# A change to a kernel

A Trainium2 kernel in raw Bass for eight cores. Each change is traced through the code before it is run; then its result is given, and at the end why.

## The inputs

From the reference program:

~~~python
kernel_name = 'mk_recurrent_d2_jaxref_r8_1193d6'
~~~

The reference program's inputs, by name, type and shape, before any split over the cores:

~~~text
L0_attn_x: float32 [2, 1024, 128]
L0_attn_wq: float32 [128, 128]
L0_attn_wk: float32 [128, 128]
L0_attn_wv: float32 [128, 128]
L0_attn_wo: float32 [128, 128]
L0_ffn_w_gate: float32 [352, 128]
L0_ffn_w_up: float32 [352, 128]
L0_ffn_w_down: float32 [128, 352]
L1_attn_w_qkvb: float32 [3088, 128]
L1_attn_w_o: float32 [128, 1024]
L1_attn_ln_g: float32 [128]
L1_attn_ln_b: float32 [128]
L1_ffn_Wr: float32 [128, 4]
L1_ffn_br: float32 [4]
L1_ffn_W1: float32 [4, 128, 512]
L1_ffn_b1: float32 [4, 512]
L1_ffn_W2: float32 [4, 512, 128]
L1_ffn_b2: float32 [4, 128]
~~~

## The kernel

This version passes the check below. Parts that the changes do not touch are left out, as marked.

~~~python
import concourse.bass as bass
from concourse import mybir
from contextlib import ExitStack
CORES = 8
P = 128
SEQS, SEQ, D = 2, 1024, 128
BLOCKS = SEQ // P
HALF = SEQ // 2
HB = BLOCKS // 2
CHUNKS = 4
CHUNK_TILES = [[(i, t) for i in (2 * n, 2 * n + 1) for t in range(SEQS)] for n in range(CHUNKS)]
DVE_TILES = (2, 0, 0, 0)
HEADS, DH = 16, 64
HD = HEADS * DH
FF0 = 352
BLK = 16
EXPERTS, FF1, TOPK = 4, 512, 2
FT = FF1 // P
NF = EXPERTS * FT
SMALL = HEADS + EXPERTS
NB = 3 * HD + SMALL
EPS = 1e-5
SCALE0 = float(D) ** -0.5
SCALE1 = float(DH) ** -0.5
def recurrent_d2_kernel(nc, x, w_attn0, w_gate_up, w_down, rope, w_qkvb, w_o, rows, w1, b1, w2, b2, out):
# ... lines 26 to 28 left out
    X_AX = mybir.AxisListType.X
    STEP = 2.0 ** 22 - 4.0
    ctx = ExitStack()
    with ctx:
# ... lines 33 to 44 left out
        ROPE = XN_ROPE[:, 2 * SEQ:4 * SEQ].rearrange("p (m s) -> p m s", m=2)
        KC, KS = KCS[:, 0, :, :], KCS[:, 1, :, :]
        PR, PT = PRT[:, 0, :, :], PRT[:, 1, :, :]
        WA = sb("WA", [P, 6, D])
        WVO = sb("WVO", [P, D])
        WGU_ALL = sb("WGU", [P, 2 * 3 * D])
        WGU = WGU_ALL[:, :].rearrange("p (n c k) -> p n c k", n=2, c=3)
        WD = sb("WD", [P, FF0])
        WGUT = sb("WGUT", [P, 2, FF0])
        WDT = sb("WDT", [P, 3, D])
        WB = sb("WB", [P, NB])
# ... lines 56 to 63 left out
        lower = sb("lower", [P, EXPERTS, EXPERTS])
# ... lines 65 to 71 left out
        QP = sb("QP", [P, 2, 2, SEQS, P])
        QR = sb("QR", [P, 2, SEQS, P])
# ... lines 74 to 78 left out
        q_x = quant_buffers("q_x", SEQS * D)
        q_w = quant_buffers("q_w", 2 * 3 * D)
        q_d = quant_buffers("q_d", FF0)
        q_h = quant_buffers("q_h", 2 * FF0)
        smax = sb("smax", [P, SEQS, 2])
        nmax = sb("nmax", [P, SEQS])
        rsum = sb("rsum", [P, SEQS, 2])
        rall = sb("rall", [P, SEQS])
        rinv = sb("rinv", [P, SEQS])
        AT = sb("AT", [P, SEQS, P])
        tg = sb("tg", [P, SEQS, FF0])
        sg = sb("sg", [P, SEQS, FF0])
# ... lines 91 to 100 left out
        tb = sb("tb", [P, SEQS, HEADS])
        sig = sb("sig", [P, SEQS, HEADS])
        nlg = sb("nlg", [P, SEQS, EXPERTS])
        nlmax = sb("nlmax", [P, SEQS])
        lexp = sb("lexp", [P, SEQS, EXPERTS])
        gt = sb("gt", [P, SEQS, EXPERTS, EXPERTS])
        eq = sb("eq", [P, SEQS, EXPERTS, EXPERTS])
        rank = sb("rank", [P, SEQS, EXPERTS])
        wsel = sb("wsel", [P, SEQS, EXPERTS])
        wsum = sb("wsum", [P, SEQS])
        gw = sb("gw", [P, SEQS, EXPERTS])
# ... lines 112 to 115 left out
        rs = sb("rs", [P, 4, HEADS])
        rr = sb("rr", [P, 4, HEADS])
        dots = sb("dots", [P, 4, HEADS])
        nd = sb("nd", [P, 4, HEADS])
        zz = sb("zz", [P, 3, HEADS])
        rz = sb("rz", [P, 3, HEADS])
        cc = sb("cc", [P, 10, HEADS])
        OX = sb("OX", [P, HD])
        OV = WB[:, 0:2 * HD].rearrange("p (t c) -> p t c", t=SEQS)
        OT = XNT
        hT = sb("hT", [P, 8, SEQS * P])
        mo = sb("mo", [P, 2, SEQS, D])
        tm = sb("tm", [P, SEQS, D])
        gm = sb("gm", [P, SEQS, D])
# ... lines 130 to 138 left out
        HH = pb("HH", [P, 1024])
        YY = pb("YY", [P, 1024])
        XT_SLOTS = (R0[:, 0:512], R0[:, 512:1024], R1[:, 0:512], R1[:, 512:1024])
        K_SLOTS = (HH[:, 512:1024], YY[:, 0:512], R0[:, 0:512], R0[:, 512:1024])
        S_SLOTS = (R1, HH)
        HQ_SLOTS = (YY[:, 512:1024], R0[:, 512:1024])
        GU_SLOTS = (YY, R0)
        QK_SLOTS = (R1, R0, HH, R1)
        V_SLOTS = (YY, R0)
        DOWN = (YY[:, 0:D], HH[:, 512:512 + D])
# ... lines 149 to 154 left out
        x_in = [sem(f"x_in{n}") for n in range(CHUNKS)]
        wgu_in, wd_in, wa_in = sem("wgu_in"), sem("wd_in"), sem("wa_in")
# ... lines 157 to 159 left out
        ident_zeroed, const_ready = sem("ident_zeroed"), sem("const_ready")
# ... lines 161 to 164 left out
        wvo_done, wvo_ready = sem("wvo_done"), sem("wvo_ready")
        q_done, q_prod, qr_ready = sem("q_done"), sem("q_prod"), sem("qr_ready")
        k_done, kc_ready, ks_ready = sem("k_done"), sem("kc_ready"), sem("ks_ready")
        xq_ready, xqT_done, xqT_copied = sem("xq_ready"), sem("xqT_done"), sem("xqT_copied")
        x_scaled, x_sized, w_scaled, w_sized = sem("x_scaled"), sem("x_sized"), sem("w_scaled"), sem("w_sized")
        h_scaled, h_sized = sem("h_scaled"), sem("h_sized")
        d_scaled, d_sized = sem("d_scaled"), sem("d_sized")
        x_rounded, w_inverse, w_rounded = sem("x_rounded"), sem("w_inverse"), sem("w_rounded")
# ... lines 173 to 175 left out
        scores_done, nmax_ready, p_ready = sem("scores_done"), sem("nmax_ready"), sem("p_ready")
        pT_done, pT_copied = sem("pT_done"), sem("pT_copied")
        at_done, at_copied, s_done = sem("at_done"), sem("at_copied"), sem("s_done")
        gu_done, gate_tanh, h_read, hq_ready = sem("gu_done"), sem("gate_tanh"), sem("h_read"), sem("hq_ready")
# ... lines 180 to 182 left out
        small_done, beta_tanh, logits_read = sem("small_done"), sem("beta_tanh"), sem("logits_read")
        logits_ready, lexp_ready, gates_ready = sem("logits_ready"), sem("lexp_ready"), sem("gates_ready")
        qk_done, qk_relu, qk_exp, feat_ready = sem("qk_done"), sem("qk_relu"), sem("qk_exp"), sem("feat_ready")
        prod_ready = sem("prod_ready")
        v_done = sem("v_done")
        o0_ready, v1_read, o1_ready = sem("o0_ready"), sem("v1_read"), sem("o1_ready")
        oT_done, oT_copied, wo_done = sem("oT_done"), sem("oT_copied"), sem("wo_done")
        mlp1_done, hT_ready, mlp2_done = sem("mlp1_done"), sem("hT_ready"), sem("mlp2_done")
# ... lines 191 to 220 left out
        def _(pool):
# ... lines 222 to 231 left out
            def chunk_rstd(n):
                cols = slice(4 * n, 4 * n + 4)
                pool.wait_ge(var_ready, n + 1)
# ... lines 235 to 251 stand in the diff
            by_block(q_d, 3, WD[:, :], FF0 // BLK).then_inc(d_scaled, 1)
            pool.wait_ge(d_rounded, 1)
            by_block(q_d, 1, WD[:, :], FF0 // BLK).then_inc(wd_quant, 1)
            for t in range(SEQS):
                pool.wait_ge(var1_ready, t + 1)
                gp.tensor_tensor(rstd1[:, t:t + 1], ve1[:, t:t + 1], minus_half[:, 0:1], ALU.pow).then_inc(rstd1_ready, 1)
            def product(n, f0, f1):
# ... lines 259 to 267 stand in the diff
            for t in range(SEQS):
                rstd_out(t)
        @block.scalar
        def _(act):
            sc = nc.scalar
            for n in (1, 3):
                act.dma_start(X[:, 2 * n:2 * n + 2, :, :], x[:, 2 * n:2 * n + 2, :, :]).then_inc(x_in[n], 16)
            act.dma_start(WA[:, :, :], w_attn0).then_inc(wa_in, 16)
# ... lines 276 to 284 stand in the diff
            def copy_xnT(n):
                act.wait_ge(xnT_done, n + 1)
                sc.activation(XNT[:, :, 2 * n:2 * n + 2, :], XT_SLOTS[n].rearrange("p (t i k) -> p t i k", t=SEQS, i=2),
                              ACT.Copy).then_inc(xnT_ready, 1)
            def size(q, src, b0, width):
                return sc.activation(q[4][:, b0:b0 + width], src, ACT.Abs, scale=STEP)
            def size_weights():
                act.wait_ge(w_scaled, 1)
                size(q_w, WGU_ALL[:, :], 0, 2 * 3 * D).then_inc(w_sized, 1)
            def size_w_down():
                act.wait_ge(d_scaled, 1)
                size(q_d, WD[:, :], 0, FF0).then_inc(d_sized, 1)
# ... lines 297 to 317 stand in the diff
            size_w_down()
            copy_wguT(0, 0)
            copy_wguT(1, 1)
            def gate(t):
                act.wait_ge(gu_done, t + 1)
                sc.activation(tg[:, t, :], GU_SLOTS[t][:, 0:FF0], ACT.Tanh, scale=0.5).then_inc(gate_tanh, 1)
            def exp_scores(t, h):
                act.wait_ge(nmax_ready, t + 1)
                sc.activation(PR[:, t, h * HALF:h * HALF + HALF], S_SLOTS[t][:, h * 512:h * 512 + 512], ACT.Exp,
                              bias=nmax[:, t:t + 1], scale=SCALE0, accum_out=rsum[:, t, h:h + 1]).then_inc(p_ready, 1)
            def copy_pT(t):
                act.wait_ge(pT_done, 2 * t + 1)
                sc.activation(PT[:, t, 0:HALF], S_SLOTS[t][:, 0:512], ACT.Copy).then_inc(pT_copied, 1)
# ... lines 331 to 333 left out
            def copy_pT1(t):
                act.wait_ge(pT_done, 2 * t + 2)
                sc.activation(PT[:, t, HALF:SEQ], S_SLOTS[t][:, 512:1024], ACT.Copy).then_inc(pT_copied, 1)
            def copy_hidden(t):
                act.wait_ge(hqT_done, t + 1)
                sc.activation(hqT[:, 0:2, t, :], HQ_SLOTS[t][:, 0:2 * P].rearrange("p (c k) -> p c k", c=2), ACT.Copy).then_inc(hqT_copied, 1)
                sc.activation(hqT[0:96, 2, t, :], HQ_SLOTS[t][0:96, 2 * P:3 * P], ACT.Copy).then_inc(hqT_copied, 1)
            def tanh_down(t):
                act.wait_ge(down_done, t + 1)
                sc.activation(td[:, t, :], DOWN[t], ACT.Tanh, scale=0.5).then_inc(down_tanh, 1)
            def copy_x1T(t):
                act.wait_ge(x1T_done, t + 1)
                sc.activation(x1T[:, t, :], X1T_SLOTS[t], ACT.Copy).then_inc(x1T_ready, 1)
# ... lines 347 to 371 stand in the diff
            def exp(n):
# ... lines 373 to 381 stand in the diff
            act.wait_ge(small_done, 1)
            sc.activation(tb[:, :, :], SM[:, :, 0:HEADS], ACT.Tanh, scale=0.5).then_inc(beta_tanh, 1)
# ... lines 384 to 389 left out
            def copy_oT(t, half):
                act.wait_ge(oT_done, 2 * t + half + 1)
                sc.activation(OT[:, t, 4 * half:4 * half + 4, :].rearrange("p c k -> p (c k)"),
                              OT_SLOTS[t][:, half * 512:half * 512 + 512], ACT.Copy).then_inc(oT_copied, 1)
            for f in range(NF):
                act.wait_ge(mlp1_done, f + 1)
                if f >= 8:
                    act.wait_ge(mlp2_done, f // FT - 1)
                sc.activation(hT[:, f % 8, :], H[f], ACT.Gelu, bias=B1[:, f:f + 1]).then_inc(hT_ready, 1)
            act.wait_ge(gwT_done, 1)
# ... lines 400 to 410 stand in the diff
            steps = [0]
            def mark(ins):
                steps[0] += 1
                ins.then_inc(dve_step, 1)
                return steps[0]
            def need(step):
                dve.wait_ge(dve_step, step)
            def link(ins):
                need(mark(ins))
            def blocks(ap):
                return ap.rearrange("p (n k) -> p n k", k=BLK)
            def one_statistic(col):
                return v.bn_stats(st[:, col, :], X[:, col // 2, col % 2, :])
            def statistics(n):
                dve.wait_ge(x_in[n], 16)
                for col in range(4 * n, 4 * n + 4):
                    last = one_statistic(col)
                return mark(last)
            def moments(n, step):
# ... lines 430 to 436 stand in the diff
                cols = slice(4 * n, 4 * n + 4)
                v.scalar_tensor_tensor(nmr[:, cols], mv[:, cols, 0], -1.0, rstd[:, cols], ALU.mult, ALU.mult).then_inc(nmr_ready, 1)
                for i, t in CHUNK_TILES[n][:DVE_TILES[n]]:
                    col = 2 * i + t
                    v.tensor_scalar(XN[:, i, t, :], X[:, i, t, :], mv[:, col, 0:1], rstd[:, col:col + 1],
                                    ALU.subtract, ALU.mult).then_inc(xn_dve, 1)
            def block_max(q, src, b):
                return v.tensor_reduce(q[0][:, b], blocks(src), axis=X_AX, op=ALU.max, apply_absolute_value=True)
            def block_scale(q, b):
                return v.tensor_scalar(q[1][:, b], q[0][:, b], 1.0 / 6.0, 1e-12, ALU.mult, ALU.max)
            def block_inverse(q, b):
                return v.reciprocal(q[3][:, b], q[1][:, b])
            def times(q, part, dst, src, b):
                n = b.stop - b.start
# ... lines 451 to 495 stand in the diff
                dve.wait_ge(k_done, n + 1)
                dve.wait_ge(rope_in[n // 2], 16)
                return v.tensor_tensor(dst[:, :, chunk(n)], by_seq(K_SLOTS[n]),
                                       ROPE[:, table, chunk(n)].unsqueeze(1).broadcast_to([P, SEQS, 2 * P]), ALU.mult)
            def cosine(n):
# ... lines 501 to 529 stand in the diff
                return mark(v.tensor_reduce(smax[:, t, h:h + 1], S_SLOTS[t][:, h * 512:h * 512 + 512], axis=X_AX, op=ALU.max))
            def row_max(t, step):
                need(step)
                v.tensor_scalar(nmax[:, t:t + 1], smax[:, t, 0:1], smax[:, t, 1:2], -SCALE0, ALU.max, ALU.mult).then_inc(nmax_ready, 1)
# ... lines 534 to 541 stand in the diff
            def times_up(t):
                v.tensor_tensor(sg[:, t, :], sg[:, t, :], GU_SLOTS[t][:, 512:512 + FF0], ALU.mult).then_inc(h_read, 1)
            nb = FF0 // BLK
            b, e = [slice(t * nb, t * nb + nb) for t in range(SEQS)], [slice(t * FF0, t * FF0 + FF0) for t in range(SEQS)]
            def half_scales(t):
                ins = v.tensor_scalar(q_h[2][:, b[t]], q_h[0][:, b[t]], 1.0 / 6.0, 2e-12, ALU.mult, ALU.max)
                step = mark(ins)
                v.tensor_scalar(q_h[1][:, b[t]], q_h[0][:, b[t]], 0.5 / 6.0, 1e-12, ALU.mult, ALU.max)
# ... lines 550 to 589 stand in the diff
            def attention_gated(t):
# ... lines 591 to 594 left out
            def variance(t):
# ... lines 596 to 598 left out
                v.tensor_scalar(ve1[:, t:t + 1], mv1[:, t, 1:2], EPS, None, ALU.add).then_inc(var1_ready, 1)
            def normalise1(t):
# ... lines 601 to 621 stand in the diff
            residual(1)
            variance(1)
            normalise1(1)
            def features(n):
                dve.wait_ge(qk_exp, n + 1)
                v.scalar_tensor_tensor(F[:, n, :], QK_SLOTS[n][:, :], 0.0, EX[:, n, :], ALU.max, ALU.add).then_inc(feat_ready, 1)
            def sum_features(n):
                dve.wait_ge(feat_ready, n + 1)
                return mark(v.tensor_reduce(fs[:, n, :], by_head(F[:, n, :]), axis=X_AX, op=ALU.add))
            def dot(n, k):
                dve.wait_ge(prod_ready, k)
                return mark(v.tensor_reduce(dots[:, n, :], by_head(PD[:, n, :]), axis=X_AX, op=ALU.add))
# ... lines 634 to 641 stand in the diff
            dve.wait_ge(beta_tanh, 1)
# ... lines 643 to 720 stand in the diff
            def weigh_expert(ex):
                for t in range(SEQS):
                    y = Y[ex][:, t * D:(t + 1) * D]
                    ins = v.scalar_tensor_tensor(mo[:, ex % 2, t, :], y, gw[:, t, ex:ex + 1], mo[:, (ex + 1) % 2, t, :],
# ... lines 725 to 734 left out
            def attended(t):
                dve.wait_ge(wo_done, t + 1)
                return mark(v.tensor_tensor(y1[:, t, :], WO_SLOTS[t], x1n[:, t, :], ALU.add))
            def statistic2(t):
                return mark(v.bn_stats(st2[:, t, :], y1[:, t, :]))
            def moments2(t):
                return mark(v.bn_aggr(mv2[:, t, :], st2[:, t, :]))
            def variance2(t):
                v.tensor_scalar(ve2[:, t:t + 1], mv2[:, t, 1:2], EPS, None, ALU.add).then_inc(var2_ready, 1)
            def centred(t):
                return mark(v.scalar_tensor_tensor(yn[:, t, :], y1[:, t, :], mv2[:, t, 0:1], gscale[:, t, :], ALU.subtract, ALU.mult))
            def result(t):
# ... lines 747 to 761 stand in the diff
            ky = attended(1)
            need(ky)
            ky = statistic2(1)
# ... lines 765 to 773 left out
        def _(pe):
# ... lines 775 to 779 left out
            def transpose_xn(n):
                for tile in range(4):
# ... lines 782 to 787 left out
                    last = tr(XT_SLOTS[n][:, (2 * t + i) * P:(2 * t + i + 1) * P], XN[:, 2 * n + i, t, :], ident[:, :])
                last.then_inc(xnT_done, 1)
            def keys(n):
                pe.wait_ge(xnT_ready, n + 1)
# ... lines 792 to 822 stand in the diff
                    w = min(P, FF0 - c * P)
                    last = tr(YY[:, n * 512 + c * P:n * 512 + c * P + w], WGU[0:w, n, c, :], ident[0:w, 0:w])
                last.then_inc(wguT_done, 1)
            def gate_up(t):
                for n in range(2):
# ... lines 828 to 842 stand in the diff
                for i in range(HB):
# ... lines 844 to 855 stand in the diff
            def transpose_hidden(t):
                pe.wait_ge(hq_ready, t + 1)
                for n in range(3):
                    w = min(P, FF0 - n * P)
                    last = tr(HQ_SLOTS[t][0:w, n * P:(n + 1) * P], sg[:, t, n * P:n * P + w], ident[:, :])
# ... lines 861 to 867 left out
            def transpose_x1n(t):
                pe.wait_ge(x1n_ready, t + 1)
                tr(X1T_SLOTS[t], x1n[:, t, :], ident[:, :]).then_inc(x1T_done, 1)
            def transpose_w_down():
                pe.wait_ge(wd_quant, 1)
                pe.wait_ge(h_read, 1)
                for c in range(3):
                    w = min(P, FF0 - c * P)
                    last = tr(YY[0:w, (c + 1) * D:(c + 2) * D], WD[:, c * P:c * P + w], ident[:, :])
# ... lines 877 to 911 stand in the diff
            pe.wait_ge(feat_ready, 2)
# ... lines 913 to 918 stand in the diff
# ... lines 919 to 934 left out
            def moe(f0, f1):
                for f in range(f0, f1):
                    if f < NF:
# ... lines 938 to 980 stand in the diff
# ... lines 981 to 1003 left out
    for core in range(CORES):
# ... lines 1005 to 1015 left out
~~~

## The check

Each version is built for the chip and then run in the instruction-level simulator with its race detector on. The run must end, and the outputs must be finite and agree with the reference within bounds. A version can fail by a data race, a semaphore race, a deadlock, NaN or inf, wrong values, a read of memory that it has not written, or a refusal by the build. The simulator fills memory that was never written with NaN and refuses most reads of bytes that still belong to an earlier tile.

## Change 1, to the kernel above

~~~diff
--- before.py
+++ after.py
@@ -235,17 +235,17 @@
                 gp.tensor_tensor(rstd[:, cols], ve[:, cols], minus_half[:, :], ALU.pow).then_inc(rstd_ready, 1)
             for n in range(CHUNKS):
                 chunk_rstd(n)
-            pool.wait_ge(q_prod, 1)
-            gp.tensor_tensor(QR[:, 0, :, :], QP[:, 0, 0, :, :], QP[:, 0, 1, :, :], ALU.add).then_inc(qr_ready, 1)
-            pool.wait_ge(q_prod, 3)
-            gp.tensor_tensor(QR[:, 1, :, :], QP[:, 1, 0, :, :], QP[:, 1, 1, :, :], ALU.subtract).then_inc(qr_ready, 1)
             def by_block(q, part, a, n):
                 return gp.tensor_tensor(a.rearrange("p (n k) -> p n k", k=BLK), a.rearrange("p (n k) -> p n k", k=BLK),
                                         q[part][:, 0:n].unsqueeze(2).broadcast_to([P, n, BLK]), ALU.mult)
             pool.wait_ge(x_rounded, 1)
             by_block(q_x, 1, xq[:, :], SEQS * D // BLK).then_inc(xq_ready, 1)
+            pool.wait_ge(q_prod, 1)
+            gp.tensor_tensor(QR[:, 0, :, :], QP[:, 0, 0, :, :], QP[:, 0, 1, :, :], ALU.add).then_inc(qr_ready, 1)
             pool.wait_ge(w_inverse, 1)
             by_block(q_w, 3, WGU_ALL[:, :], 2 * 3 * D // BLK).then_inc(w_scaled, 1)
+            pool.wait_ge(q_prod, 3)
+            gp.tensor_tensor(QR[:, 1, :, :], QP[:, 1, 0, :, :], QP[:, 1, 1, :, :], ALU.subtract).then_inc(qr_ready, 1)
             pool.wait_ge(w_rounded, 1)
             by_block(q_w, 1, WGU_ALL[:, :], 2 * 3 * D // BLK).then_inc(wgu_quant, 1)
             pool.wait_ge(d_inverse, 1)
@@ -259,9 +259,9 @@
                 pool.wait_ge(feat_ready, max(f0, f1) + 1)
                 gp.tensor_tensor(PD[:, n, :], F[:, f0, :], F[:, f1, :], ALU.mult).then_inc(prod_ready, 1)
             product(0, 0, 1)
+            product(2, 2, 3)
             product(1, 1, 2)
             product(3, 1, 3)
-            product(2, 2, 3)
             def rstd_out(t):
                 pool.wait_ge(var2_ready, t + 1)
                 gp.tensor_tensor(rstd2[:, t:t + 1], ve2[:, t:t + 1], minus_half[:, 0:1], ALU.pow).then_inc(rstd2_ready, 1)
@@ -276,9 +276,9 @@
             act.dma_start(ROPE[:, :, HALF:SEQ], rope[:, :, HALF:SEQ]).then_inc(rope_in[1], 16)
             act.wait_ge(const_ready, 1)
             sc.activation(table[:, :], minus_half[:, 0:1], ACT.Exp)
-            def normalise(n):
+            def normalise(n, first, last):
                 act.wait_ge(nmr_ready, n + 1)
-                for i, t in CHUNK_TILES[n][DVE_TILES[n]:]:
+                for i, t in CHUNK_TILES[n][first:last]:
                     col = 2 * i + t
                     sc.activation(XN[:, i, t, :], X[:, i, t, :], ACT.Identity, bias=nmr[:, col:col + 1],
                                   scale=rstd[:, col:col + 1]).then_inc(xn_act, 1)
@@ -297,21 +297,22 @@
             def size_hidden(t):
                 act.wait_ge(h_scaled, t + 1)
                 size(q_h, sg[:, t, :], t * FF0, FF0).then_inc(h_sized, 1)
-            normalise(0)
+            normalise(0, DVE_TILES[0], 4)
             copy_xnT(0)
-            normalise(1)
+            normalise(1, 0, 1)
             act.wait_ge(x_scaled, 1)
             size(q_x, xq[:, :], 0, SEQS * D).then_inc(x_sized, 1)
-            copy_xnT(1)
-            normalise(2)
-            copy_xnT(2)
-            normalise(3)
-            copy_xnT(3)
+            normalise(1, 1, 4)
             act.wait_ge(wvo_done, 1)
             sc.activation(WVO[:, :], YY[:, 896:1024], ACT.Copy).then_inc(wvo_ready, 1)
-            size_weights()
+            normalise(2, 0, 4)
+            copy_xnT(1)
+            copy_xnT(2)
+            normalise(3, 0, 4)
             act.wait_ge(xqT_done, 1)
             sc.activation(xqT[:, :, :].rearrange("p t k -> p (t k)"), YY[:, 512:768], ACT.Copy).then_inc(xqT_copied, 1)
+            copy_xnT(3)
+            size_weights()
             def copy_wguT(k, n):
                 act.wait_ge(wguT_done, k + 1)
                 sc.activation(WGUT[:, n, :], YY[:, n * 512:n * 512 + FF0], ACT.Copy).then_inc(wguT_copied, 1)
@@ -347,25 +348,25 @@
             gate(0)
             exp_scores(0, 0)
             exp_scores(0, 1)
+            gate(1)
+            exp_scores(1, 0)
             size_hidden(0)
-            gate(1)
+            exp_scores(1, 1)
             copy_pT(0)
             copy_pT1(0)
             act.wait_ge(wdT_done, 1)
             sc.activation(WDT[:, 0:2, :].rearrange("p c d -> p (c d)"), YY[:, D:3 * D], ACT.Copy).then_inc(wdT_copied, 1)
             sc.activation(WDT[0:96, 2, :], YY[0:96, 3 * D:4 * D], ACT.Copy).then_inc(wdT_copied, 1)
-            exp_scores(1, 0)
-            exp_scores(1, 1)
+            copy_pT(1)
+            size_hidden(1)
             copy_hidden(0)
             copy_at(0)
-            size_hidden(1)
+            copy_pT1(1)
             tanh_down(0)
-            copy_pT(1)
-            copy_pT1(1)
+            copy_hidden(1)
             copy_at(1)
+            tanh_down(1)
             copy_x1T(0)
-            copy_hidden(1)
-            tanh_down(1)
             def relu(n):
                 act.wait_ge(qk_done, n + 1)
                 sc.activation(EX[:, n, :], QK_SLOTS[n][:, :], ACT.Relu, scale=-1.0).then_inc(qk_relu, 1)
@@ -373,9 +374,9 @@
                 act.wait_ge(qk_relu, n + 1)
                 sc.activation(EX[:, n, :], EX[:, n, :], ACT.Exp, scale=-1.0).then_inc(qk_exp, 1)
             relu(0)
+            copy_x1T(1)
             exp(0)
             relu(1)
-            copy_x1T(1)
             exp(1)
             relu(2)
             exp(2)
@@ -400,11 +401,12 @@
             sc.activation(gwT[:, :, :], by_seq(HH[0:EXPERTS, 0:256]), ACT.Copy).then_inc(gwT_copied, 1)
             act.wait_ge(bias_done, 1)
             sc.activation(mo[:, 1, :, :], by_seq(HH[:, 512:768]), ACT.Copy).then_inc(bias_copied, 1)
-            for t in range(SEQS):
-                for half in range(2):
-                    copy_oT(t, half)
+            copy_oT(0, 0)
+            copy_oT(0, 1)
+            copy_oT(1, 0)
             act.wait_ge(moe_summed, 1)
             sc.activation(tm[:, :, :], mo[:, 1, :, :], ACT.Tanh).then_inc(moe_tanh, 1)
+            copy_oT(1, 1)
         @block.vector
         def _(dve):
             v = nc.vector
@@ -430,7 +432,9 @@
                 need(step)
                 for col in range(4 * n, 4 * n + 4):
                     last = v.bn_aggr(mv[:, col, :], st[:, col, :])
-                link(last)
+                return mark(last)
+            def spread(n, step):
+                need(step)
                 v.tensor_scalar(ve[:, 4 * n:4 * n + 4], mv[:, 4 * n:4 * n + 4, 1], EPS, None, ALU.add).then_inc(var_ready, 1)
             def normalise(n):
                 dve.wait_ge(rstd_ready, n + 1)
@@ -451,45 +455,53 @@
                 return v.tensor_tensor(blocks(dst), blocks(src), q[part][:, b].unsqueeze(2).broadcast_to([P, n, BLK]), ALU.mult)
             def rounded(q, a, e):
                 return v.scalar_tensor_tensor(a, q[4][:, e], 1.5 * STEP, a, ALU.max, ALU.subtract)
-            moments(0, statistics(0))
-            moments(1, statistics(1))
+            spread(0, moments(0, statistics(0)))
+            k = moments(1, statistics(1))
             normalise(0)
+            spread(1, k)
             own, a = XN[:, 0, :, :].rearrange("p t d -> p (t d)"), xq[:, :]
             b, e = slice(0, SEQS * D // BLK), slice(0, SEQS * D)
+            wgu, bw, ew = WGU_ALL[:, :], slice(0, 2 * 3 * D // BLK), slice(0, 2 * 3 * D)
+            wd, bd, ed = WD[:, :], slice(0, FF0 // BLK), slice(0, FF0)
             dve.wait_ge(xn_dve, 2)
             k = mark(block_max(q_x, own, b))
             dve.wait_ge(x_in[2], 16)
             one_statistic(8)
             need(k)
             k = mark(block_scale(q_x, b))
+            one_statistic(9)
+            need(k)
+            k = mark(block_inverse(q_x, b))
+            one_statistic(10)
             normalise(1)
             need(k)
-            k = mark(block_inverse(q_x, b))
-            one_statistic(9)
-            one_statistic(10)
-            s2 = mark(one_statistic(11))
-            need(k)
             times(q_x, 3, a, own, b).then_inc(x_scaled, 1)
-            moments(2, s2)
-            dve.wait_ge(x_in[3], 16)
-            for col in (12, 13, 14):
-                one_statistic(col)
-            s3 = mark(one_statistic(15))
-            normalise(2)
-            moments(3, s3)
+            s2 = moments(2, mark(one_statistic(11)))
+            spread(2, s2)
             dve.wait_ge(x_sized, 1)
             k = mark(rounded(q_x, a, e))
+            s3 = moments(3, statistics(3))
+            normalise(2)
+            spread(3, s3)
+            need(k)
+            rounded(q_x, a, e).then_inc(x_rounded, 1)
+            dve.wait_ge(wgu_in, 16)
+            kw = mark(block_max(q_w, wgu, bw))
             dve.wait_ge(q_done, 1)
             dve.wait_ge(rope_in[0], 16)
             Q = HH[:, 0:512].rearrange("p (m t k) -> p m t k", m=2, t=SEQS)
+            def swapped(m):
+                v.tensor_tensor(QP[:, 1, m, :, :], Q[:, m, :, :], ROPE[:, 1 - m, 0:P].unsqueeze(1).broadcast_to([P, SEQS, P]),
+                                ALU.mult).then_inc(q_prod, 1)
             v.tensor_tensor(QP[:, 0, :, :, :], Q, ROPE[:, :, 0:P].unsqueeze(2).broadcast_to([P, 2, SEQS, P]),
                             ALU.mult).then_inc(q_prod, 1)
-            for m in range(2):
-                v.tensor_tensor(QP[:, 1, m, :, :], Q[:, m, :, :], ROPE[:, 1 - m, 0:P].unsqueeze(1).broadcast_to([P, SEQS, P]),
-                                ALU.mult).then_inc(q_prod, 1)
             normalise(3)
-            need(k)
-            rounded(q_x, a, e).then_inc(x_rounded, 1)
+            need(kw)
+            kw = mark(block_scale(q_w, bw))
+            swapped(0)
+            need(kw)
+            block_inverse(q_w, bw).then_inc(w_inverse, 1)
+            swapped(1)
             def chunk(n):
                 return slice(2 * n * P, 2 * n * P + 2 * P)
             def roped(n, table, dst):
@@ -501,29 +513,23 @@
                 roped(n, 0, KC).then_inc(kc_ready, 1)
             def sine(n):
                 roped(n, 1, KS).then_inc(ks_ready, 1)
-            wgu, bw, ew = WGU_ALL[:, :], slice(0, 2 * 3 * D // BLK), slice(0, 2 * 3 * D)
-            wd, bd, ed = WD[:, :], slice(0, FF0 // BLK), slice(0, FF0)
-            dve.wait_ge(wgu_in, 16)
-            need(mark(block_max(q_w, wgu, bw)))
-            need(mark(block_scale(q_w, bw)))
-            block_inverse(q_w, bw).then_inc(w_inverse, 1)
             cosine(0)
-            sine(0)
-            cosine(1)
-            sine(1)
             dve.wait_ge(wd_in, 16)
             kd = mark(block_max(q_d, wd, bd))
+            cosine(1)
+            sine(0)
+            sine(1)
             dve.wait_ge(w_sized, 1)
             kw = mark(rounded(q_w, wgu, ew))
             need(kd)
             kd = mark(block_scale(q_d, bd))
             need(kw)
             rounded(q_w, wgu, ew).then_inc(w_rounded, 1)
+            cosine(2)
+            cosine(3)
             need(kd)
             block_inverse(q_d, bd).then_inc(d_inverse, 1)
-            cosine(2)
             sine(2)
-            cosine(3)
             sine(3)
             def half_max(t, h):
                 dve.wait_ge(scores_done, ((1, 3), (2, 4))[t][h])
@@ -534,8 +540,11 @@
             half_max(0, 0)
             half_max(1, 0)
             dve.wait_ge(d_sized, 1)
-            need(mark(rounded(q_d, wd, ed)))
+            kd = mark(rounded(q_d, wd, ed))
+            km = half_max(0, 1)
+            need(kd)
             rounded(q_d, wd, ed).then_inc(d_rounded, 1)
+            row_max(0, km)
             def silu(t):
                 dve.wait_ge(gate_tanh, t + 1)
                 return mark(v.scalar_tensor_tensor(sg[:, t, :], tg[:, t, :], 1.0, GU_SLOTS[t][:, 0:FF0], ALU.add, ALU.mult))
@@ -550,40 +559,46 @@
                 return step
             def half_inverse(t):
                 return v.reciprocal(q_h[3][:, b[t]], q_h[2][:, b[t]])
-            ks = silu(0)
-            km = half_max(0, 1)
+            need(silu(0))
+            times_up(0)
+            dve.wait_ge(h_read, 1)
+            need(mark(block_max(q_h, sg[:, 0, :], b[0])))
+            k0 = half_scales(0)
+            km = half_max(1, 1)
+            need(k0)
+            k0 = mark(half_inverse(0))
+            row_max(1, km)
+            need(k0)
+            times(q_h, 3, sg[:, 0, :], sg[:, 0, :], b[0]).then_inc(h_scaled, 1)
+            ks = silu(1)
+            dve.wait_ge(p_ready, 2)
+            kr = mark(v.tensor_tensor(rall[:, 0:1], rsum[:, 0, 0:1], rsum[:, 0, 1:2], ALU.add))
             need(ks)
-            times_up(0)
-            row_max(0, km)
-            dve.wait_ge(h_read, 1)
-            link(block_max(q_h, sg[:, 0, :], b[0]))
-            k0 = half_scales(0)
-            need(k0)
-            link(half_inverse(0))
-            times(q_h, 3, sg[:, 0, :], sg[:, 0, :], b[0]).then_inc(h_scaled, 1)
+            times_up(1)
             dve.wait_ge(h_sized, 1)
             k0 = mark(rounded(q_h, sg[:, 0, :], e[0]))
-            km = half_max(1, 1)
+            dve.wait_ge(h_read, 2)
+            k1 = mark(block_max(q_h, sg[:, 1, :], b[1]))
             need(k0)
             k0 = mark(rounded(q_h, sg[:, 0, :], e[0]))
-            row_max(1, km)
+            need(k1)
+            k1 = half_scales(1)
+            need(k1)
+            k1 = mark(half_inverse(1))
             need(k0)
             times(q_h, 1, sg[:, 0, :], sg[:, 0, :], b[0]).then_inc(hq_ready, 1)
-            need(silu(1))
-            times_up(1)
-            dve.wait_ge(h_read, 2)
-            link(block_max(q_h, sg[:, 1, :], b[1]))
-            k1 = half_scales(1)
-            dve.wait_ge(p_ready, 2)
-            kr = mark(v.tensor_tensor(rall[:, 0:1], rsum[:, 0, 0:1], rsum[:, 0, 1:2], ALU.add))
-            need(k1)
-            k1 = mark(half_inverse(1))
-            need(kr)
-            kr = mark(v.reciprocal(rinv[:, 0:1], rall[:, 0:1]))
             need(k1)
             times(q_h, 3, sg[:, 1, :], sg[:, 1, :], b[1]).then_inc(h_scaled, 1)
+            need(kr)
+            k0 = mark(v.reciprocal(rinv[:, 0:1], rall[:, 0:1]))
+            dve.wait_ge(p_ready, 4)
+            kr = mark(v.tensor_tensor(rall[:, 1:2], rsum[:, 1, 0:1], rsum[:, 1, 1:2], ALU.add))
+            need(kr)
+            kr = mark(v.reciprocal(rinv[:, 1:2], rall[:, 1:2]))
             dve.wait_ge(h_sized, 2)
-            k1 = mark(rounded(q_h, sg[:, 1, :], e[1]))
+            need(mark(rounded(q_h, sg[:, 1, :], e[1])))
+            need(mark(rounded(q_h, sg[:, 1, :], e[1])))
+            times(q_h, 1, sg[:, 1, :], sg[:, 1, :], b[1]).then_inc(hq_ready, 1)
             def ffn_gated(t):
                 dve.wait_ge(down_tanh, t + 1)
                 return mark(v.scalar_tensor_tensor(g0[:, t, :], td[:, t, :], 1.0, DOWN[t], ALU.add, ALU.mult))
@@ -601,21 +616,12 @@
                 dve.wait_ge(rstd1_ready, t + 1)
                 v.tensor_scalar(x1n[:, t, :], x1[:, t, :], mv1[:, t, 0:1], rstd1[:, t:t + 1], ALU.subtract,
                                 ALU.mult).then_inc(x1n_ready, 1)
-            k0 = ffn_gated(0)
+            need(ffn_gated(0))
             need(k0)
-            need(kr)
             need(attention_gated(0))
             residual(0)
             variance(0)
-            dve.wait_ge(p_ready, 4)
-            kr = mark(v.tensor_tensor(rall[:, 1:2], rsum[:, 1, 0:1], rsum[:, 1, 1:2], ALU.add))
-            need(k1)
-            k1 = mark(rounded(q_h, sg[:, 1, :], e[1]))
             normalise1(0)
-            need(kr)
-            kr = mark(v.reciprocal(rinv[:, 1:2], rall[:, 1:2]))
-            need(k1)
-            times(q_h, 1, sg[:, 1, :], sg[:, 1, :], b[1]).then_inc(hq_ready, 1)
             need(ffn_gated(1))
             need(kr)
             need(attention_gated(1))
@@ -634,8 +640,10 @@
             def weigh(dst, values, coef):
                 return v.tensor_tensor(by_head(dst), by_head(values),
                                        cc[:, coef, :].unsqueeze(2).broadcast_to([P, HEADS, DH]), ALU.mult)
+            full = [P, SEQS, EXPERTS, EXPERTS]
+            other = nlg[:, :, :].unsqueeze(2).broadcast_to(full)
+            theirs = nlg[:, :, :].unsqueeze(3).broadcast_to(full)
             features(0)
-            s0 = sum_features(0)
             features(1)
             s1 = sum_features(1)
             dve.wait_ge(small_done, 1)
@@ -643,78 +651,77 @@
             dve.wait_ge(rows_in, 16)
             v.scalar_tensor_tensor(nlg[:, :, :], SM[:, :, HEADS:SMALL], -1.0, ROWS[:, 2 * D:].unsqueeze(1).broadcast_to([P, SEQS, EXPERTS]),
                                    ALU.mult, ALU.subtract).then_inc(logits_read, 1)
+            features(2)
             dve.wait_ge(logits_read, 1)
             v.tensor_reduce(nlmax[:, :], nlg[:, :, :], axis=X_AX, op=ALU.min).then_inc(logits_ready, 1)
-            features(2)
-            full = [P, SEQS, EXPERTS, EXPERTS]
-            other = nlg[:, :, :].unsqueeze(2).broadcast_to(full)
-            theirs = nlg[:, :, :].unsqueeze(3).broadcast_to(full)
+            dve.wait_ge(const_ready, 6)
+            k = mark(v.tensor_tensor(eq[:, :, :, :], other, theirs, ALU.is_equal))
+            v.tensor_tensor(gt[:, :, :, :], other, theirs, ALU.is_lt)
+            kb = mark(v.tensor_scalar(sig[:, :, :], tb[:, :, :], 0.5, 0.5, ALU.mult, ALU.add))
+            need(k)
+            k = mark(v.tensor_tensor(eq[:, :, :, :], eq[:, :, :, :], lower[:, :, :].unsqueeze(1).broadcast_to(full), ALU.mult))
             features(3)
+            need(k)
+            k = mark(v.tensor_tensor(gt[:, :, :, :], gt[:, :, :, :], eq[:, :, :, :], ALU.add))
             s2 = sum_features(2)
+            need(k)
+            kq = mark(v.tensor_reduce(rank[:, :, :], gt[:, :, :, :], axis=X_AX, op=ALU.add))
             s3 = sum_features(3)
-            need(s3)
+            s0 = sum_features(0)
+            d0 = dot(0, 1)
+            need(s0)
             ks = mark(v.reciprocal(rs[:, :, :], fs[:, :, :]))
-            d0 = dot(0, 1)
-            d1 = dot(1, 2)
-            d3 = dot(3, 3)
+            d2 = dot(2, 2)
+            d1 = dot(1, 3)
             need(ks)
             v.tensor_tensor(rr[:, 1:3, :], rs[:, 1:3, :], rs[:, 2:4, :], ALU.mult)
             v.tensor_tensor(rr[:, 0, :], rs[:, 0, :], rs[:, 1, :], ALU.mult)
-            ks = mark(v.tensor_tensor(rr[:, 3, :], rs[:, 1, :], rs[:, 3, :], ALU.mult))
-            dve.wait_ge(beta_tanh, 1)
-            kb = mark(v.tensor_scalar(sig[:, :, :], tb[:, :, :], 0.5, 0.5, ALU.mult, ALU.add))
-            d2 = dot(2, 4)
-            dve.wait_ge(const_ready, 6)
-            v.tensor_tensor(gt[:, :, :, :], other, theirs, ALU.is_lt)
-            k = mark(v.tensor_tensor(eq[:, :, :, :], other, theirs, ALU.is_equal))
-            need(d2)
+            v.tensor_tensor(rr[:, 3, :], rs[:, 1, :], rs[:, 3, :], ALU.mult)
+            d3 = dot(3, 4)
+            need(kq)
+            dve.wait_ge(lexp_ready, 2)
+            k = mark(v.scalar_tensor_tensor(wsel[:, :, :], rank[:, :, :], float(TOPK), lexp[:, :, :], ALU.is_lt, ALU.mult))
+            need(d3)
             kn = mark(v.tensor_tensor(nd[:, :, :], dots[:, :, :], rr[:, :, :], ALU.mult))
             need(k)
-            k = mark(v.tensor_tensor(eq[:, :, :, :], eq[:, :, :, :], lower[:, :, :].unsqueeze(1).broadcast_to(full), ALU.mult))
+            k = mark(v.tensor_reduce(wsum[:, :], wsel[:, :, :], axis=X_AX, op=ALU.add))
             need(kn)
-            v.tensor_scalar(zz[:, 0, :], nd[:, 0, :], EPS, None, ALU.add)
+            v.scalar_tensor_tensor(zz[:, 2, :], nd[:, 1, :], EPS, nd[:, 2, :], ALU.add, ALU.add)
             v.tensor_scalar(zz[:, 1, :], nd[:, 3, :], EPS, None, ALU.add)
-            kz = mark(v.scalar_tensor_tensor(zz[:, 2, :], nd[:, 1, :], EPS, nd[:, 2, :], ALU.add, ALU.add))
+            kz = mark(v.tensor_scalar(zz[:, 0, :], nd[:, 0, :], EPS, None, ALU.add))
             need(k)
-            k = mark(v.tensor_tensor(gt[:, :, :, :], gt[:, :, :, :], eq[:, :, :, :], ALU.add))
+            k = mark(v.reciprocal(wsum[:, :], wsum[:, :]))
+            need(kb)
+            k4 = mark(v.tensor_tensor(cc[:, 4, :], sig[:, 1, :], nd[:, 2, :], ALU.mult))
             need(kz)
             kz = mark(v.reciprocal(rz[:, :, :], zz[:, :, :]))
             need(k)
-            k = mark(v.tensor_reduce(rank[:, :, :], gt[:, :, :, :], axis=X_AX, op=ALU.add))
-            k4 = mark(v.tensor_tensor(cc[:, 4, :], sig[:, 1, :], nd[:, 2, :], ALU.mult))
+            v.scalar_tensor_tensor(gw[:, :, :], wsel[:, :, :], 0.5, wsum[:, :].unsqueeze(2).broadcast_to([P, SEQS, EXPERTS]),
+                                   ALU.mult, ALU.mult).then_inc(gates_ready, 1)
             need(kz)
+            k3 = mark(v.tensor_tensor(cc[:, 3, :], nd[:, 3, :], rz[:, 1, :], ALU.mult))
             k9 = mark(v.scalar_tensor_tensor(cc[:, 9, :], sig[:, 0, :], SCALE1 / (1 + EPS), rz[:, 0, :], ALU.mult, ALU.mult))
-            k3 = mark(v.tensor_tensor(cc[:, 3, :], nd[:, 3, :], rz[:, 1, :], ALU.mult))
             k8 = mark(v.scalar_tensor_tensor(cc[:, 8, :], sig[:, 0, :], SCALE1 / (1 + EPS), rz[:, 2, :], ALU.mult, ALU.mult))
+            need(k3)
+            k5 = mark(v.tensor_tensor(cc[:, 5, :], cc[:, 4, :], cc[:, 3, :], ALU.mult))
             need(k9)
             k0 = mark(v.tensor_tensor(cc[:, 0, :], cc[:, 9, :], nd[:, 0, :], ALU.mult))
-            need(k3)
-            k5 = mark(v.tensor_tensor(cc[:, 5, :], cc[:, 4, :], cc[:, 3, :], ALU.mult))
+            need(k5)
+            k6 = mark(v.tensor_tensor(cc[:, 6, :], cc[:, 5, :], cc[:, 3, :], ALU.mult))
+            k1 = mark(v.scalar_tensor_tensor(cc[:, 1, :], cc[:, 5, :], SCALE1, rz[:, 2, :], ALU.mult, ALU.mult))
+            need(k6)
+            k7 = mark(v.tensor_tensor(cc[:, 7, :], nd[:, 1, :], cc[:, 6, :], ALU.subtract))
             need(k0)
             dve.wait_ge(v_done, 1)
             weigh(OV[:, 0, :], V_SLOTS[0][:, :], 0).then_inc(o0_ready, 1)
-            dve.wait_ge(lexp_ready, 2)
-            k = mark(v.scalar_tensor_tensor(wsel[:, :, :], rank[:, :, :], float(TOPK), lexp[:, :, :], ALU.is_lt, ALU.mult))
-            need(k5)
-            k1 = mark(v.scalar_tensor_tensor(cc[:, 1, :], cc[:, 5, :], SCALE1, rz[:, 2, :], ALU.mult, ALU.mult))
-            k6 = mark(v.tensor_tensor(cc[:, 6, :], cc[:, 5, :], cc[:, 3, :], ALU.mult))
-            need(k)
-            k = mark(v.tensor_reduce(wsum[:, :], wsel[:, :, :], axis=X_AX, op=ALU.add))
-            need(k6)
-            k7 = mark(v.tensor_tensor(cc[:, 7, :], nd[:, 1, :], cc[:, 6, :], ALU.subtract))
-            need(k)
-            k = mark(v.reciprocal(wsum[:, :], wsum[:, :]))
             need(k7)
             k2 = mark(v.tensor_tensor(cc[:, 2, :], cc[:, 7, :], cc[:, 8, :], ALU.mult))
-            need(k)
-            v.scalar_tensor_tensor(gw[:, :, :], wsel[:, :, :], 0.5, wsum[:, :].unsqueeze(2).broadcast_to([P, SEQS, EXPERTS]),
-                                   ALU.mult, ALU.mult).then_inc(gates_ready, 1)
+            dve.wait_ge(v_done, 2)
+            weigh(OV[:, 1, :], V_SLOTS[1][:, :], 1).then_inc(v1_read, 1)
             need(k2)
             k = mark(weigh(OX[:, :], V_SLOTS[0][:, :], 2))
-            dve.wait_ge(v_done, 2)
-            weigh(OV[:, 1, :], V_SLOTS[1][:, :], 1).then_inc(v1_read, 1)
+            dve.wait_ge(v1_read, 1)
             need(k)
-            dve.wait_ge(v1_read, 1)
             for half in range(2):
                 cols = slice(half * 512, half * 512 + 512)
                 v.tensor_tensor(OV[:, 1, cols], OV[:, 1, cols], OX[:, cols], ALU.add).then_inc(o1_ready, 1)
@@ -747,15 +754,18 @@
                 dve.wait_ge(rstd2_ready, t + 1)
                 v.scalar_tensor_tensor(OUT[:, t, :], yn[:, t, :], rstd2[:, t:t + 1], gbias[:, t, :], ALU.mult, ALU.add).then_inc(out_ready, 1)
             dve.wait_ge(moe_tanh, 1)
-            link(v.scalar_tensor_tensor(gm[:, :, :], tm[:, :, :], 1.0, mo[:, 1, :, :], ALU.add, ALU.mult))
+            kg = mark(v.scalar_tensor_tensor(gm[:, :, :], tm[:, :, :], 1.0, mo[:, 1, :, :], ALU.add, ALU.mult))
+            ky = attended(0)
+            need(kg)
             kg = mark(v.tensor_tensor(gscale[:, :, :], gm[:, :, :], ROWS[:, 0:D].unsqueeze(1).broadcast_to([P, SEQS, D]), ALU.mult))
+            need(ky)
+            ky = statistic2(0)
             kb = mark(v.tensor_tensor(gbias[:, :, :], gm[:, :, :], ROWS[:, D:2 * D].unsqueeze(1).broadcast_to([P, SEQS, D]), ALU.mult))
-            ky = attended(0)
+            need(ky)
+            ky = moments2(0)
             need(kb)
             kb = mark(v.tensor_tensor(gbias[:, :, :], gbias[:, :, :], x1[:, :, :], ALU.add))
             need(ky)
-            need(statistic2(0))
-            need(moments2(0))
             variance2(0)
             need(kg)
             kc = centred(0)
@@ -792,31 +802,31 @@
                 mm(K_SLOTS[n], WA[:, 2, :], XNT[:, :, 2 * n:2 * n + 2, :], start=True, stop=True).then_inc(k_done, 1)
             transpose_xn(0)
             pe.wait_ge(wa_in, 16)
+            mm(YY[:, 896:1024], WA[:, 4, :], WA[:, 5, :], start=True, stop=True).then_inc(wvo_done, 1)
             pe.wait_ge(xnT_ready, 1)
             for m in range(2):
                 last = mm(HH[:, m * 256:m * 256 + 256], WA[:, m, :], XNT[:, :, 0, :], start=True, stop=True)
             last.then_inc(q_done, 1)
             transpose_xn(1)
+            transpose_xn(2)
             keys(0)
-            mm(YY[:, 896:1024], WA[:, 4, :], WA[:, 5, :], start=True, stop=True).then_inc(wvo_done, 1)
-            transpose_xn(2)
             keys(1)
             transpose_xn(3)
-            keys(2)
-            keys(3)
             def transpose_xq():
                 pe.wait_ge(wvo_ready, 1)
                 pe.wait_ge(xq_ready, 1)
                 for t in range(SEQS):
                     last = tr(YY[:, 512 + t * P:512 + (t + 1) * P], xq[:, t * P:(t + 1) * P], ident[:, :])
                 last.then_inc(xqT_done, 1)
-            def scores(h, t):
+            def scores_cosine(h, t):
+                pe.wait_ge(qr_ready, 1)
+                pe.wait_ge(kc_ready, 2 * h + 2)
+                mm(S_SLOTS[t][:, h * 512:h * 512 + 512], QR[:, 0, t, :], KC[:, t, h * HALF:h * HALF + HALF], start=True, stop=False)
+            def scores_sine(h, t):
                 pe.wait_ge(qr_ready, 2)
-                pe.wait_ge(kc_ready, 2 * h + 2)
                 pe.wait_ge(ks_ready, 2 * h + 2)
-                cols = slice(h * HALF, h * HALF + HALF)
-                mm(S_SLOTS[t][:, h * 512:h * 512 + 512], QR[:, 0, t, :], KC[:, t, cols], start=True, stop=False)
-                mm(S_SLOTS[t][:, h * 512:h * 512 + 512], QR[:, 1, t, :], KS[:, t, cols], start=False, stop=True).then_inc(scores_done, 1)
+                mm(S_SLOTS[t][:, h * 512:h * 512 + 512], QR[:, 1, t, :], KS[:, t, h * HALF:h * HALF + HALF],
+                   start=False, stop=True).then_inc(scores_done, 1)
             def transpose_gate_up(n):
                 pe.wait_ge(wgu_quant, 1)
                 for c in range(3):
@@ -828,15 +838,21 @@
                     last = mm(GU_SLOTS[t][:, n * 512:n * 512 + FF0], xqT[:, t, :], WGUT[:, n, :], start=True, stop=True)
                 last.then_inc(gu_done, 1)
             transpose_xq()
-            scores(0, 0)
-            scores(0, 1)
+            keys(2)
+            scores_cosine(0, 0)
+            keys(3)
+            scores_cosine(0, 1)
+            scores_sine(0, 0)
+            scores_sine(0, 1)
+            scores_cosine(1, 0)
             pe.wait_ge(xqT_copied, 1)
             transpose_gate_up(0)
             transpose_gate_up(1)
+            scores_sine(1, 0)
             pe.wait_ge(wguT_copied, 2)
             gate_up(0)
-            scores(1, 0)
-            scores(1, 1)
+            scores_cosine(1, 1)
+            scores_sine(1, 1)
             gate_up(1)
             def transpose_p(t, h):
                 pe.wait_ge(p_ready, 2 * t + h + 1)
@@ -844,12 +860,13 @@
                     last = tr(S_SLOTS[t][:, h * 512 + i * P:h * 512 + (i + 1) * P],
                               PR[:, t, h * HALF + i * P:h * HALF + (i + 1) * P], ident[:, :])
                 last.then_inc(pT_done, 1)
-            def attend(t):
-                for i in range(BLOCKS):
+            def attend(t, i0, i1):
+                for i in range(i0, i1):
                     if i % HB == 0:
                         pe.wait_ge(pT_copied, 2 * t + i // HB + 1)
                     last = mm(S_SLOTS[t][:, 0:P], XN[:, i, t, :], PT[:, t, i * P:(i + 1) * P], start=i == 0, stop=i == BLOCKS - 1)
-                last.then_inc(at_done, 1)
+                if i1 == BLOCKS:
+                    last.then_inc(at_done, 1)
             def attention_out(t):
                 pe.wait_ge(at_copied, t + 1)
                 mm(S_SLOTS[t][:, P:2 * P], AT[:, t, :], WVO[:, :], start=True, stop=True).then_inc(s_done, 1)
@@ -877,35 +894,36 @@
                 last.then_inc(wdT_done, 1)
             def project(t, col, R, m):
                 return mm(R[:, m * 512:m * 512 + 512], x1T[:, t, :], WB[:, col + m * 512:col + m * 512 + 512], start=True, stop=True)
+            transpose_w_down()
             transpose_p(0, 0)
             transpose_p(0, 1)
-            transpose_w_down()
-            attend(0)
+            transpose_p(1, 0)
+            transpose_p(1, 1)
+            attend(0, 0, 6)
             transpose_hidden(0)
-            attention_out(0)
+            attend(0, 6, BLOCKS)
             pe.wait_ge(wdT_copied, 2)
             down(0)
-            transpose_p(1, 0)
-            transpose_p(1, 1)
-            attend(1)
+            attention_out(0)
+            attend(1, 0, 4)
+            transpose_hidden(1)
+            attend(1, 4, BLOCKS)
+            down(1)
+            attention_out(1)
             transpose_x1n(0)
-            attention_out(1)
-            transpose_hidden(1)
             pe.wait_ge(wb_in, 16)
             pe.wait_ge(x1T_ready, 1)
             project(0, 0, QK_SLOTS[0], 0)
-            down(1)
             project(0, 0, QK_SLOTS[0], 1).then_inc(qk_done, 1)
             project(0, HD, QK_SLOTS[1], 0)
+            transpose_x1n(1)
             project(0, HD, QK_SLOTS[1], 1).then_inc(qk_done, 1)
             def values(t, half):
                 return project(t, 2 * HD, V_SLOTS[t], half)
-            values(0, 0)
-            transpose_x1n(1)
-            values(0, 1).then_inc(v_done, 1)
             pe.wait_ge(x1T_ready, 2)
             project(1, 0, QK_SLOTS[2], 0)
             project(1, 0, QK_SLOTS[2], 1).then_inc(qk_done, 1)
+            values(0, 0)
             pe.wait_ge(feat_ready, 1)
             project(1, HD, QK_SLOTS[3], 0)
             project(1, HD, QK_SLOTS[3], 1).then_inc(qk_done, 1)
@@ -913,6 +931,7 @@
             for t in range(SEQS):
                 last = mm(SM[:, t, :], x1T[:, t, :], WB[:, 3 * HD:], start=True, stop=True)
             last.then_inc(small_done, 1)
+            values(0, 1).then_inc(v_done, 1)
             values(1, 0)
             pe.wait_ge(logits_read, 1)
             values(1, 1).then_inc(v_done, 1)
@@ -938,43 +957,44 @@
                         mlp1(f)
                     if f > FT:
                         mlp2((f - FT - 1) // FT, (f - FT - 1) % FT)
-            def transpose_heads(t):
-                for n in range(HD // P):
-                    if t == 0:
-                        pe.wait_ge(o0_ready, 1)
-                    else:
-                        pe.wait_ge(o1_ready, n // 4 + 1)
+            def transpose_heads(t, half):
+                pe.wait_ge((o0_ready, o1_ready)[t], (1, half + 1)[t])
+                for n in range(4 * half, 4 * half + 4):
                     last = tr(OT_SLOTS[t][:, n * P:(n + 1) * P], OV[:, t, n * P:(n + 1) * P], ident[:, :])
-                    if n % 4 == 3:
-                        last.then_inc(oT_done, 1)
-            def heads_out(t):
-                pe.wait_ge(oT_copied, 2 * t + 2)
-                for n in range(HD // P):
+                last.then_inc(oT_done, 1)
+            def heads_out(t, half):
+                pe.wait_ge(oT_copied, 2 * t + half + 1)
+                for n in range(4 * half, 4 * half + 4):
                     last = mm(WO_SLOTS[t], OT[:, t, n, :], WO[:, n, :], start=n == 0, stop=n == HD // P - 1)
-                last.then_inc(wo_done, 1)
+                if half == 1:
+                    last.then_inc(wo_done, 1)
             pe.wait_ge(w1_in, 16)
             moe(0, FT + 1)
             pe.wait_ge(w2_in, 16)
             moe(FT + 1, NF)
+            moe(NF, NF + 1)
             pe.wait_ge(gates_ready, 1)
-            pe.wait_ge(hT_ready, NF - 1)
             for t in range(SEQS):
                 last = tr(HH[0:EXPERTS, t * P:(t + 1) * P], gw[:, t, :], ident[:, :])
             last.then_inc(gwT_done, 1)
-            moe(NF, NF + 1)
+            moe(NF + 1, NF + 3)
             pe.wait_ge(gwT_copied, 1)
             pe.wait_ge(b2_in, 16)
             for t in range(SEQS):
                 last = mm(HH[:, 512 + t * D:512 + (t + 1) * D], gwT[:, t, :], B2[:, :], start=True, stop=True)
             last.then_inc(bias_done, 1)
-            moe(NF + 1, NF + FT + 1)
+            transpose_heads(0, 0)
+            moe(NF + 3, NF + 5)
             pe.wait_ge(bias_copied, 1)
-            transpose_heads(0)
-            transpose_heads(1)
+            transpose_heads(0, 1)
             pe.wait_ge(wo_in, 16)
             pe.wait_ge(v1_read, 1)
-            heads_out(0)
-            heads_out(1)
+            heads_out(0, 0)
+            transpose_heads(1, 0)
+            heads_out(0, 1)
+            transpose_heads(1, 1)
+            heads_out(1, 0)
+            heads_out(1, 1)
 def kernel(**inputs):
     import numpy as np
     import concourse.bacc as bacc
~~~

### Trace

1. Hunks in diff order.
 - Pool: the two QR operations (`q_prod`, `qr_ready`) move among the `q_x`/`q_w` scalings. `product(2, 2, 3)` becomes second.
 - ACT: `normalise` takes a tile range. The xnT, WVO, xqT, pT, hidden, down, x1T and oT copies are reordered.
 - DVE: `moments` splits into `moments`/`spread`. The quantisation, rope, softmax, feature, gating and coefficient chains are re-interleaved.
 - DVE: the `v1_read` product now precedes the `OX` product. The tail is interleaved.
 - PE: `scores` splits into cosine and sine parts. Transposes, `attend`, `down` and `values` move.
 - PE: around the gate transpose, `moe(NF, NF + 1)` moves up and `pe.wait_ge(hT_ready, NF - 1)` disappears. Heads are handled by halves.

2. Statistics. `spread(1, k)` needs the mark of chunk 1's `bn_aggr`, and `normalise(0)` reads mv after `spread(0, ...)` has waited on chunk 0. Chunk 2 is marked through `one_statistic(11)`, which follows cols 8 to 10. Chunk 3 goes through `statistics(3)`, which has its own `x_in[3]` wait. `normalise(2)` follows `spread(2, s2)`. Every mv read is covered.

3. Does Q survive until all reads are done? `scores_cosine(0, 1)` overwrites HH[:, 0:512] and waits only on `qr_ready` 1, which implies `q_prod` 1 rather than 3. It also needs `kc_ready` 2, which `cosine(1)` increments on DVE after `swapped(0)` and `swapped(1)` in that queue. The Trainium skill calls the VectorE queue strict FIFO, so `kc_ready` 2 stands behind those reads.

4. Split score groups. Cosine (0,0) opens R1 bank 0, (0,1) HH bank 0, (1,0) R1 bank 1 and (1,1) HH bank 1. Nothing else starts a group in those banks before the matching sine, since `keys(3)` writes R0 and the gate transposes write YY. R1's XT slots 2 and 3 are copied before `keys(2)` and `keys(3)` pass `xnT_ready` 3 and 4. The sine order (0,0), (0,1), (1,0), (1,1) gives `scores_done` 1..4, as `((1, 3), (2, 4))[t][h]` expects for each t and h.

5. Early deadlock question: ACT waits on `xqT_done` before `copy_xnT(3)`. PE reaches `transpose_xq` after `transpose_xn(3)`, whose tiles come from ACT's earlier `normalise(3, 0, 4)`. `xq_ready` needs `x_rounded`, which DVE issues without `keys(3)`. `keys(3)` comes afterwards, so the order is acyclic. `cosine(2)` needs `k_done` 3, and the `w_sized` it stands behind comes from `size_weights`, after `copy_xnT(3)`.

6. Attention. `transpose_w_down` waits on `h_read` 1, so `silu(0)` and `times_up(0)` have read YY. `transpose_p(1, h)` waits on `p_ready` 3 and 4. `pT_copied` rises in ACT order pT(0), pT1(0), pT(1), pT1(1), giving 1..4, and `attend` waits on 1, 2, 3, 4. `down(1)` writes HH bank 1 after `attend(1, 4, BLOCKS)` has passed `pT_copied` 4. ACT's `exp_scores(1, 0)` needs `nmax_ready` 2, produced before `h_scaled` 1, so `size_hidden(0)` behind it is reached. `h_sized` 2 sits behind `copy_pT(1)`, which needs only `p_ready` 3. No cycle appears.

7. DVE hidden-state chain. `k0` at `need(k0)` in front of `attention_gated(0)` is the mark of `rinv[:, 0:1]`. `kr` in front of `attention_gated(1)` marks `rinv[:, 1:2]`. Both resolve to the right producer.

8. Projections. `values(0, 0)` writes YY[0:512] after `x1T_ready` 1, which follows both readers of `DOWN[0]`. `project(0, HD, ...)` writes R0 after `down(1)`, behind the hidden copies. X1T_SLOTS is left out, so the new place of `transpose_x1n` cannot be fully judged.

9. Products. The Pool order n = 0, 2, 1, 3 gives counts 1, 2, 3, 4, and the dots use `dot(0, 1)`, `dot(2, 2)`, `dot(1, 3)`, `dot(3, 4)`: matched. `need(s0)` follows s1, s2 and s3 in the queue. For the sig product, `dve.wait_ge(beta_tanh, 1)` still stands before the `rows_in` wait. k3 then k5 then k6 then k7 then k2 each have a need. `cc[:, 1]` is issued before k7, which is needed before `weigh(OV[:, 1, :], ...)`.

10. `v1_read` no longer implies that `OX` has read V_SLOTS[0], which is YY. Does `heads_out(0, 0)` then write YY? WO_SLOTS is left out. `o1_ready` still follows OX, so an OT slot in YY would be safe. The question stays open on unseen lines.

11. Gate transpose. Formerly `gates_ready` 1 and `hT_ready` 15 preceded the writes to `HH[0:EXPERTS, t * P:(t + 1) * P]`. `hT_ready` 15 means that the Gelu reads of `H[0]`..`H[14]` have finished. Now only `moe(NF, NF + 1)` and `gates_ready` precede them.

12. Does the moved moe step supply that order? At f = 16 there is no mlp1, and mlp2((16-5)//4, (16-5)%4) = mlp2(2, 3) consumes hidden tiles 10 and 11. Its input needs `hT_ready` 12, three short of 15. `gates_ready` comes from the DVE routing chain and says nothing about Gelu. `gwT_copied` does follow all 16 Gelus on ACT, but it is met after the transpose.

13. Where does H[14] live? H itself is left out. During the MoE, YY and R0 hold V until DVE weighs them, so H and Y are left with R1 and HH. With two alternating HH banks, even f is in bank 0, and the old count NF - 1 fits exactly: H[14] in bank 0, H[15] in bank 1. Reusing a bank for mlp1(15) needs only Gelu 13, that is `hT_ready` 14. Gelu 14 can then still be reading HH bank 0 while PE transposes into it. The Trainium skill states that a TensorE write and a ScalarE read in one bank and quadrant collide, and here the bytes may overlap too.

14. The remaining tail. `transpose_heads(0, 0)` comes after the `gwT_copied` wait. Half 1 comes after `bias_copied`. `moe(NF + 1..)` totals up to NF + 5, the former end. `oT_copied` follows the order 1..4, and `moe_tanh` precedes copy_oT(1, 1) without a cycle, since `moe_summed` depends on moe steps issued before the heads.

15. Weighing. The strongest finding is the dropped `hT_ready` wait: HH bank 0 written by PE with no order against the late Gelu reads. The placement of H is inferred from the removed count. Second, and only possible, is YY under `v1_read`. The other reorderings keep their waits. The forecast is a data race in PSUM.

Verdict before the run: it fails with a data race (chance of passing: 27 in 100).

### Result

The version failed with a data race.

~~~text
PsumBankConflict: PSUM bank conflict (core 0): PE WRITE(HH) and the earlier Activation READ(HH) both use PSUM bank 4, partitions 0-31, and nothing orders them: the earlier instruction is Activation instruction #80 and engine PE is only synchronized with Activation instructions through #79.
Prior Instruction I-272 : ACT Activation wait:S[mlp2_done]>=2 out=[dt.float32@hT_set+1536:[[2048, 128], [1, 256]]] in=[dt.float32@HH_set:[[1024, 128], [1, 256]], dt.float32@B1_set+14:[[16, 128], [1, 1]], 1, 0] func=ActivationFunctionType.Gelu  update:S[hT_ready]++1
Current Instruction I-927 :  PE Matmult wait:S[gates_ready]>=1 out=[dt.float32@HH_set:[[1024, 4], [1, 128]]] in=[dt.float32@ident_set:[[128, 128], [1, 128]], dt.float32@gw_set:[[8, 128], [1, 4]]] start_tensor_calc=True stop_tensor_calc=True is_transpose=True tile_size=(128, 32) tile_position=(0, 0) 
~~~

## Trying a fix

Steps 11 to 13 found it: Activation #80 is Gelu f = 14 (`B1_set+14`, slot 14 % 8 = 6, `hT_set+1536`), reading HH bank 4. PE, synchronized through #79, waits only on `gates_ready`. Restore the wait for `hT_ready` 15 directly before the gate transposes.

~~~diff
--- before.py
+++ after.py
@@ -975,4 +975,5 @@
             moe(NF, NF + 1)
             pe.wait_ge(gates_ready, 1)
+            pe.wait_ge(hT_ready, NF - 1)
             for t in range(SEQS):
                 last = tr(HH[0:EXPERTS, t * P:(t + 1) * P], gw[:, t, :], ident[:, :])
~~~

Count 15 puts Gelu 14 before both writes to `HH[0:EXPERTS, ...]`. No cycle arises: Gelus 12 to 14 need `mlp2_done` 2, produced by steps already issued on PE, and `mlp1(14)` is issued too. The remaining risk lies in the later tail, where heads now interleave with the MoE and `v1_read` no longer covers the OX read. `WO_SLOTS` is left out but likely lies in R0, which `v1_read` still covers, so passing is much more likely. Chance of passing: 88 in 100.

The patched version passed the check.

The patched version passed; it was not run on a chip. The restored wait puts the reported Gelu before the gate transposes, which cures the race and gives up only the dropped wait's overlap there; the rest of the change stays. The forecast's R0 for `WO_SLOTS` is a guess at a left-out line. The pass reports no race there but does not show where those slots lie.

## Why change 1 failed

The rule is in the Trainium skill: two engines may not access one PSUM bank and quadrant unordered. `gates_ready` comes from VectorE and orders no Gelu. Before the change, `pe.wait_ge(hT_ready, NF - 1)` protected these lines. On a chip an overlap raises PSUM_COLLISION and corrupts data; here the bytes overlap too.

The trace in hindsight. Steps 11 to 13 decided it. Two side claims are false. Step 6: `copy_pT(1)` "needs only `p_ready` 3"; it waits on `pT_done` 3, and PE issues that behind `transpose_w_down`, which waits on `wd_quant` and `h_read`. Step 14: the moe steps are "issued before the heads"; `transpose_heads(0, 0)` is issued before `moe(NF + 3, NF + 5)`. Neither creates a cycle. Step 10's remark that an OT slot in YY would be safe behind `o1_ready` can hold only for `OT_SLOTS[1]`: `transpose_heads(0, half)` waits on `o0_ready`, which DVE gives before the `OX` product. Step 13 had to infer H, since its definition is left out; the message confirms H[14] in HH's first bank, with overlapping bytes. Step 10's doubt, YY under `v1_read`, applies to the patched version as well, and no race was reported there; steps 8 and 10 rested on left-out slots.

To carry over. When a wait before a PSUM write is removed, count which accesses of that bank by other engines the remaining waits actually cover. A semaphore from another engine covers the last ScalarE read only if the chain behind it waits for that read.
